# A change to a kernel

A Trainium2 kernel in raw Bass. Each change is traced through the code before it is run; then its result is given, and at the end why.

## The inputs

The reference program's inputs, by name, type and shape:

~~~text
r_dense_x: float32 [1024, 13]
r_discrete_x: int32 [1024, 26]
L0_rec_lin_emb: float32 [26, 100000, 1]
L0_rec_emb_W: float32 [26, 100000, 16]
L0_rec_dense_W: float32 [13, 1]
L0_rec_dense_b: float32 [1]
L0_rec_W1: float32 [429, 1024]
L0_rec_b1: float32 [1024]
L0_rec_bn1_g: float32 [1024]
L0_rec_bn1_b: float32 [1024]
L0_rec_W2: float32 [1024, 512]
L0_rec_b2: float32 [512]
L0_rec_bn2_g: float32 [512]
L0_rec_bn2_b: float32 [512]
L0_rec_W3: float32 [512, 256]
L0_rec_b3: float32 [256]
L0_rec_bn3_g: float32 [256]
L0_rec_bn3_b: float32 [256]
L0_rec_Wout: float32 [256, 1]
L0_rec_bout: float32 [1]
L0_rec_dense_proj: float32 [13, 16]
L0_rec_cin_W0: float32 [128, 39, 39]
L0_rec_cin_W1: float32 [128, 128, 39]
L0_rec_cin_W2: float32 [128, 128, 39]
L0_rec_cin_out_W: float32 [384, 1]
L0_rec_cin_out_b: float32 [1]
~~~

## The kernel

This version passes the check below. Parts that the changes do not touch are left out, as marked.

~~~python
import concourse.bass as bass
from concourse import mybir
from contextlib import ExitStack
import math
P = 128
B = 1024
NS = 26
ND = 13
N = NS + ND
D = 16
V = 100000
F = 128
NT = B // P
NPAIR = NT // 2
DG = 4
NG = D // DG
CW = DG * P
NCH = 2 * NG
ROT = 21
RPT = 3
KT = ROT // RPT
KR = RPT * N
KQ = 2 * N
SLOT = N + 1
XR = 2 * SLOT + 1
EW = SLOT * D
DIN = NS * D + ND
H1, H2, H3 = 1024, 512, 256
K0, K1, K2, K3 = 4, H1 // P, H2 // P, H3 // P
KLAST = DIN - (K0 - 1) * P
PW = 2 * P
ROWS = [K1, K1, K1, K2, K2, K2, K3, K3, K3, 3, K3]
AT = [sum(ROWS[:i]) for i in range(len(ROWS) + 1)]
NPRM = AT[-1]
# ... lines 35 to 41 stand in the diff
          W3, b3, g3, be3, Wout, bout, dense_proj, cin_W0, cin_W1, cin_W2, cin_out_W, cin_out_b,
          consts, out):
    fp32 = mybir.dt.float32
    fr = mybir.dt.float32r
    i32 = mybir.dt.int32
    ALU = mybir.AluOpType
    ACT = mybir.ActivationFunctionType
    AX = mybir.AxisListType
    emb_rows = emb_W.rearrange("f v d -> (f v) d")
    lin_rows = lin_emb.rearrange("f v d -> (f v) d")
    with ExitStack() as ctx:
        def sb(name, shape, dt=fp32):
            return ctx.enter_context(nc.sbuf_tensor(name, shape, dt))
        def pb(name, shape, dt=fp32):
            return ctx.enter_context(nc.psum_tensor(name, shape, dt))
# ... lines 57 to 62 stand in the diff
        scale = sb("scale", [P, K1 + K2 + K3])
        shift = sb("shift", [P, K1 + K2 + K3])
        scalars = sb("scalars", [P, 3])
# ... lines 66 to 82 stand in the diff
        dns = sb("dns", [P, NT, ND])
        L = sb("L", [P, 2, NS])
# ... lines 85 to 97 stand in the diff
        res = sb("res", [P, NT])
        with ExitStack() as early:
            def eb(name, shape, dt=fp32):
                return early.enter_context(nc.sbuf_tensor(name, shape, dt))
# ... lines 102 to 108 stand in the diff
        QL = [sb(f"QL{s}", [KR, CW], fr) for s in range(RING)]
        with ExitStack() as early:
            raw = eb("raw", [P, 2 * F * N])
        w2raw, w1raw = raw[:, 0:F * N], raw[:, F * N:2 * F * N]
        at1, at2 = K0 * H1, K0 * H1 + K2 * H3
        d1raw, d3raw, d2raw = raw[:, 0:at1], raw[:, at1:at2], raw[:, at2:at2 + K1 * H2]
        x1 = sb("x1", [P, CW])
        A1 = sb("A1", [P, K1, PW])
        A1H = sb("A1H", [P, K1, PW], fr)
        A1L = sb("A1L", [P, K1, PW], fr)
        A2, A2H, A2L = A1[:, 0:K2, :], A1H[:, 0:K2, :], A1L[:, 0:K2, :]
        A3 = sb("A3", [P, K3, NPAIR, PW])
        red = sb("red", [P, NT, P])
        redc = sb("redc", [P, P])
        psS = [pb(f"psS{s}", [P, 512]) for s in range(2)]
        psR = [pb(f"psR{s}", [P, 512]) for s in range(2)]
        psA = [pb(f"psA{s}", [P, 512]) for s in range(2)]
        psB = [pb(f"psB{s}", [P, 512]) for s in range(2)]
        idx_in = sem("idx_in")
        w2_in = sem("w2_in")
        w1_in = sem("w1_in")
        w0_in = sem("w0_in")
        prm_in = sem("prm_in")
        cst_in = sem("cst_in")
        small_in = sem("small_in")
        d1_in = sem("d1_in")
        d2_in = sem("d2_in")
        d3_in = sem("d3_in")
        emb_in = [sem(f"emb_in{p}") for p in range(2)]
        lin_in = sem("lin_in")
        out_st = sem("out_st")
        pool_step = sem("pool_step")
        pool_go = sem("pool_go")
        lin_done = sem("lin_done")
        ones_set = sem("ones_set")
        prm_ps = sem("prm_ps")
# ... lines 145 to 150 stand in the diff
        t_sb = sem("t_sb")
        sym_step = sem("sym_step")
        rotw_done = sem("rotw_done")
        rt_ps = sem("rt_ps")
        rt_hi = sem("rt_hi")
        rt_lo = sem("rt_lo")
        sel_done = sem("sel_done")
        wh_done = sem("wh_done")
        wl_done = sem("wl_done")
        prod_done = sem("prod_done")
        hi_done = sem("hi_done")
        lo_done = sem("lo_done")
        st_full = sem("st_full")
        st_free = sem("st_free")
        rot_full = sem("rot_full")
        mul_done = sem("mul_done")
        qh_done = sem("qh_done")
        ql_done = sem("ql_done")
        acc_done = sem("acc_done")
        x1_done = sem("x1_done")
# ... lines 171 to 176 stand in the diff
        fin_sb = sem("fin_sb")
# ... lines 178 to 205 stand in the diff
                         W3.rearrange("(k p) n -> p k n", p=P)).then_inc(d3_in, 16)
            sp.wait_ge(fin_sb, 1)
            sp.dma_start(out.rearrange("(p t) o -> p (t o)", t=NT), res[:, :]).then_inc(out_st, 16)
            sp.wait_ge(out_st, 16)
        @block.gpsimd
        def _(pool):
            def gather(dst, idx_col, rows, f, done):
                pool.indirect_dma_start(dst, None, rows, bass.IndirectOffsetOnAxis(ap=idx_col, axis=0),
                                        element_offset=f * V * rows.shape[1]).then_inc(done, 16)
            def gather_lin(dst):
                for p in range(2):
                    for f in range(NS):
                        gather(dst[:, p, f:f + 1], idx_lin[:, p, f:f + 1], lin_rows, f, lin_in)
            def gather_emb_next(i, copied):
                for p in range(2):
                    pool.wait_ge(emb_in[p], 16 * NS * i + 16 * NS)
                nc.gpsimd.tensor_copy(idx_emb[:, :, :], idx[:, bass.ds(2 * i + 2, 2), :]).then_inc(pool_step, 1)
                pool.wait_ge(pool_step, copied)
                for p in range(2):
                    pool.wait_ge(lo_done, 2 * i + p + 1)
                    pool.wait_ge(st_free, emptied(i, "dn", p))
# ... lines 227 to 238 left out
            with pool.Fori(1, NPAIR - 1) as i:
                gather_emb_next(i, 3 * i + 1)
                pool.wait_ge(lin_in, 2 * 16 * NS * i)
                nc.gpsimd.tensor_copy(lin[:, bass.ds(i - 1, 1), :, :].rearrange("p a t f -> p (a t) f"),
                                      L[:, :, :]).then_inc(pool_step, 1)
                nc.gpsimd.tensor_copy(idx_lin[:, :, :], idx[:, bass.ds(2 * i, 2), :]).then_inc(pool_step, 1)
                pool.wait_ge(pool_step, 3 * i + 3)
                pool.sem_inc(pool_go, 1)
                gather_lin(L)
            pool.wait_ge(lin_in, 2 * 16 * NS * (NPAIR - 1))
            nc.gpsimd.tensor_copy(lin[:, NPAIR - 2, :, :], L[:, :, :]).then_inc(lin_done, 1)
            nc.gpsimd.tensor_copy(idx_lin[:, :, :], idx[:, 2 * NPAIR - 2:2 * NPAIR, :]).then_inc(pool_step, 1)
            pool.wait_ge(pool_step, 3 * (NPAIR - 1) + 1)
            gather_lin(lin[:, NPAIR - 1, :, :])
# ... lines 253 to 288 stand in the diff
            def x_transpose(i, c):
                p, g = c // NG % 2, c % NG
                if g == 0:
# ... lines 292 to 298 stand in the diff
                for k in range(K0):
                    last = nc.tensor.transpose(ps[:, k * P:(k + 1) * P], E[t % 2][:, k * P:(k + 1) * P], ident[:, :])
                last.then_inc(st_full, 1)
            def x_copies(i, c):
                pe.wait_ge(st_free, emptied(i, "xt", c))
                ps = stage_bank(i, "x3", c)
                mm(ps[0:KR, :], sel[:, KT, :], XT[c % 2][:, :], start=True, stop=True).then_inc(st_full, 1)
            def rotate(i, c, k):
                r = KT * c + k
                if k == 0:
                    pe.wait_ge(st_free, emptied(i, "xt", c))
                if r >= 2:
                    pe.wait_ge(mul_done, KT * NCH * i + r - 1)
                mm(psR[r % 2][0:KR, :], sel[:, k, :], XT[c % 2][:, :], start=True, stop=True).then_inc(rot_full, 1)
            def products(i, c, k):
                pe.wait_ge(ql_done, KT * (NCH * i + c) + k + 1)
                ka = KQ if k == KT - 1 else KR
                q = (KT * c + k) % RING
                h, l = QH[q][:, :], QL[q][:, :]
                first, lastk = k == 0, k == KT - 1
                mm(psA[c % 2][:, :], AH[0:ka, k, :], h[0:ka, :], start=first, stop=False)
                mm(psA[c % 2][:, :], AH[0:ka, k, :], l[0:ka, :], start=False, stop=False)
                mm(psA[c % 2][:, :], AL[0:ka, k, :], h[0:ka, :], start=False, stop=lastk)
                mm(psB[c % 2][:, :], BH[:, k, :], h, start=first, stop=False)
                mm(psB[c % 2][:, :], BH[:, k, :], l, start=False, stop=False)
# ... lines 324 to 417 stand in the diff
                act.wait_ge(mul_done, KT * NCH * i + r + 1)
                copy(QH[r % RING][:, :], Q[r % 4][:, :]).then_inc(qh_done, 1)
            def empty_xt(i, c):
                copy(XT[c % 2][:, :], full(i, "xt", c)[0:XR, :]).then_inc(st_free, 1)
            def empty_x3(i, c):
                copy(X3[c % 2][:, :], full(i, "x3", c)[0:KR, :]).then_inc(st_free, 1)
# ... lines 424 to 457 stand in the diff
            act.wait_ge(d2_in, 16)
            copy(W2H[:, :, :].rearrange("p k n -> p (k n)"), d2raw).then_inc(wh_done, 1)
            act.wait_ge(d3_in, 16)
            copy(W3H[:, :, :].rearrange("p k n -> p (k n)"), d3raw).then_inc(wh_done, 1)
# ... lines 462 to 527 stand in the diff
                nc.vector.tensor_scalar(scale[:, o:o + m], prm[:, AT[3 * l + 1]:AT[3 * l + 2]], RSQ, None,
                                        ALU.mult).then_inc(aff, 1)
# ... lines 530 to 545 stand in the diff
                nc.vector.tensor_copy(E[p][:, NS * D:DIN], x)
                tt(E[p][:, (NS + 1) * D:].rearrange("b (j d) -> b j d", d=D),
                   dns[:, bass.ds(2 * i + t, 1), :].rearrange("b a j -> b j a").broadcast_to([P, ND, D]),
                   proj[:, :, :], ALU.mult).then_inc(prod_done, 1)
            def split_low(i, t):
# ... lines 551 to 557 stand in the diff
                    dve.wait_ge(st_free, emptied(i, "x3", c))
                if r >= 4:
                    dve.wait_ge(ql_done, KT * NCH * i + r - 3)
                dve.wait_ge(rot_full, KT * NCH * i + r + 1)
                tt(Q[r % 4][:, :], psR[r % 2][0:KR, :], X3[c % 2][:, :], ALU.mult).then_inc(mul_done, 1)
            def subtract(i, c, k):
                r = KT * c + k
                dve.wait_ge(qh_done, KT * NCH * i + r + 1)
                tt(QL[r % RING][:, :], Q[r % 4][:, :], QH[r % RING][:, :].bitcast(fp32),
                   ALU.subtract).then_inc(ql_done, 1)
            def chunk_products(i, c, between):
                for k in range(KT):
                    multiply(i, c, k)
                    if k:
                        subtract(i, c, k - 1)
                    between(k)
                subtract(i, c, KT - 1)
            def chunk_sum(i, c):
                dve.wait_ge(x1_done, NCH * i + c + 1)
                nc.vector.scalar_tensor_tensor(x1[:, :], psB[c % 2][:, :], prm[:, CW0:CW0 + 1], x1[:, :],
                                               ALU.add, ALU.mult).then_inc(xy_done, 1)
                dve.wait_ge(xy_done, NCH * i + c + 1)
                total = red[:, bass.ds(2 * i + c // NG, 1), :].rearrange("c a b -> c (a b)")
                part = total if c % NG == 0 else redc[:, :]
                nc.vector.tensor_reduce(part, x1[:, :].rearrange("c (d b) -> c b d", d=DG), AX.X,
                                        ALU.add).then_inc(red_done, 1)
                if c % NG:
# ... lines 585 to 602 stand in the diff
            tt(W1L[0:KLAST, K0 - 1, :], d1raw[0:KLAST, (K0 - 1) * H1:K0 * H1],
               W1H[0:KLAST, K0 - 1, :].bitcast(fp32), ALU.subtract).then_inc(wl_done, 1)
            dve.wait_ge(wh_done, 2)
            tt(W2L[:, :, :].rearrange("p k n -> p (k n)"), d2raw,
               W2H[:, :, :].rearrange("p k n -> p (k n)").bitcast(fp32), ALU.subtract).then_inc(wl_done, 1)
            dve.wait_ge(wh_done, 3)
            tt(W3L[:, :, :].rearrange("p k n -> p (k n)"), d3raw,
               W3H[:, :, :].rearrange("p k n -> p (k n)").bitcast(fp32), ALU.subtract).then_inc(wl_done, 1)
            def pair(i, final):
                for c in range(NCH):
                    t = (c + 3) // NG
# ... lines 614 to 624 stand in the diff
            pair(NPAIR - 1, True)
            dve.wait_ge(lin_done, 1)
            dve.wait_ge(lin_in, 2 * 16 * NS * NPAIR)
            nc.vector.tensor_reduce(lsum[:, :], lin[:, :, :, :].rearrange("b q t f -> b (q t) f"), AX.X,
                                    ALU.add).then_inc(aff, 1)
            tt(dlin[:, :, :], dns[:, :, :], dW[:, :].rearrange("b (a j) -> b a j", a=1).broadcast_to([P, NT, ND]),
               ALU.mult).then_inc(aff, 1)
            nc.vector.tensor_reduce(bias[:, :], scalars[:, :], AX.X, ALU.add).then_inc(aff, 1)
            dve.wait_ge(aff, steps + 3)
            nc.vector.tensor_reduce(dsum[:, :], dlin[:, :, :], AX.X, ALU.add).then_inc(aff, 1)
            dve.wait_ge(aff, steps + 4)
# ... lines 636 to 643 stand in the diff
    slot = [f if f < NS else f + 1 for f in range(N)]
    for k in range(KT + 1):
        for j in range(RPT):
            for i in range(N):
                col = k * KR + j * N + i
                rot = RPT * k + j
                if k < KT and rot == ROT - 1:
                    c[XR - 1, col] = 1.0
                    continue
                f = slot[(i + rot) % N] if k < KT else slot[i]
                c[f, col] = c[SLOT + f, col] = 1.0
    c[:, SELW:] = np.eye(P, dtype=np.float32)
# ... lines 656 to 675 left out
~~~

## The check

Each version is built for the chip and then run in the instruction-level simulator with its race detector on. The run must end, and the outputs must be finite and agree with the reference within bounds. A version can fail by a data race, a semaphore race, a deadlock, NaN or inf, wrong values, a read of memory that it has not written, or a refusal by the build. The simulator fills memory that was never written with NaN and refuses most reads of bytes that still belong to an earlier tile.

## Change 1, to the kernel above

~~~diff
--- before.py
+++ after.py
@@ -35,7 +35,15 @@
 CW0, CW1, CW2, WO = AT[9], AT[9] + 1, AT[9] + 2, AT[10]
 RSQ = 1.0 / math.sqrt(1.0 + 1e-5)
 RING = 8
-LAYER_AFTER = {3: 1, 4: 2, 5: 3}
+MP = N // 3
+PLAN = {(c, 2): ("xt", c + 2) for c in range(NCH)} | {(c, 5): ("x3", c + 2) for c in range(NCH)}
+PLAN |= {(c, 3): ("dn", (c + 2) // NG) for c in (NG - 2, 2 * NG - 2)}
+PLAN |= {(3, 0): ("out", 1, 0), (3, 3): ("out", 1, 1), (3, 4): ("out", 1, 2), (3, 6): ("out", 1, 3),
+         (4, 0): ("out", 1, 4), (4, 3): ("out", 1, 5), (4, 4): ("out", 1, 6), (4, 6): ("out", 1, 7),
+         (5, 6): ("out", 2, 0), (6, 0): ("out", 2, 1), (6, 4): ("out", 2, 2), (6, 6): ("out", 2, 3),
+         (7, 4): ("out", 3, 0), (7, 6): ("out", 3, 1)}
+SPLITS = {(4, 2): (1, 0, K1 // 2), (5, 1): (1, K1 // 2, K1 // 2), (7, 1): (2, 0, K2)}
+SW = N + ROT - 2
 TB = 12
 SELW = (KT + 1) * KR
 def build(nc, dense_x, discrete_x, lin_emb, emb_W, dense_W, dense_b, W1, b1, g1, be1, W2, b2, g2, be2,
@@ -57,6 +65,7 @@
         def sem(name):
             return ctx.enter_context(nc.semaphore(name))
         ident = sb("ident", [P, P])
+        identr = sb("identr", [P, P], fr)
         sel = sb("sel", [XR, KT + 1, KR], fr)
         ones = sb("ones", [P, 1])
         prm = sb("prm", [P, NPRM])
@@ -66,17 +75,26 @@
         bias = sb("bias", [P, 1])
         proj = sb("proj", [P, ND, D])
         dW = sb("dW", [P, ND])
+        cwH = sb("cwH", [P, 2], fr)
+        cwL = sb("cwL", [P, 2], fr)
         Vx = sb("Vx", [P, SLOT])
+        VxH = sb("VxH", [P, SLOT], fr)
+        VxL = sb("VxL", [P, SLOT], fr)
         AH = sb("AH", [KR, KT, P], fr)
         AL = sb("AL", [KR, KT, P], fr)
         BH = sb("BH", [KR, KT, P], fr)
         BL = sb("BL", [KR, KT, P], fr)
+        with ExitStack() as early:
+            C2H, C2L, C1H, C1L = [early.enter_context(nc.sbuf_tensor(name, [P, F * N], fr))
+                                  for name in ("C2H", "C2L", "C1H", "C1L")]
         W1H = sb("W1H", [P, K0, H1], fr)
         W1L = sb("W1L", [P, K0, H1], fr)
         W2H = sb("W2H", [P, K1, H2], fr)
         W2L = sb("W2L", [P, K1, H2], fr)
         W3H = sb("W3H", [P, K2, H3], fr)
         W3L = sb("W3L", [P, K2, H3], fr)
+        A0H = sb("A0H", [P, K0, PW], fr)
+        A0L = sb("A0L", [P, K0, PW], fr)
         idx = sb("idx", [P, NT, NS], i32)
         idx_emb = sb("idx_emb", [P, 2, NS], i32)
         idx_lin = sb("idx_lin", [P, 2, NS], i32)
@@ -85,13 +103,11 @@
         lin = sb("lin", [P, NPAIR, 2, NS])
         dlin = sb("dlin", [P, NT, ND])
         E = [sb(f"E{p}", [P, EW]) for p in range(2)]
-        EE = [sb(f"EE{p}", [P, D, XR]) for p in range(2)]
+        EE = [sb(f"EE{p}", [P, D, XR], fr) for p in range(2)]
         XT = [sb(f"XT{p}", [XR, CW], fr) for p in range(2)]
         X3 = [sb(f"X3{p}", [KR, CW]) for p in range(2)]
         Q = [sb(f"Q{s}", [KR, CW]) for s in range(4)]
         A0 = sb("A0", [P, K0, P])
-        A0H = sb("A0H", [P, K0, PW], fr)
-        A0L = sb("A0L", [P, K0, PW], fr)
         lsum = sb("lsum", [P, NT])
         dsum = sb("dsum", [P, NT])
         base = sb("base", [P, NT])
@@ -102,7 +118,7 @@
             cst = eb("cst", [XR, SELW])
             prm_rows = eb("prm_rows", [NPRM, P])
             T = eb("T", [P, N, SLOT])
-            sym = eb("sym", [P, N, 2 * N])
+            sym = eb("sym", [P, N * (SW + 1)])
             rotw = eb("rotw", [P, ROT, N])
             w0raw = eb("w0raw", [P, N * N])
         QH = [sb(f"QH{s}", [KR, CW], fr) for s in range(RING)]
@@ -145,6 +161,12 @@
         prm_sb = sem("prm_sb")
         aff = sem("aff")
         aff_done = sem("aff_done")
+        c2h_done = sem("c2h_done")
+        c2l_done = sem("c2l_done")
+        c1h_done = sem("c1h_done")
+        c1l_done = sem("c1l_done")
+        vh_done = sem("vh_done")
+        vl_done = sem("vl_done")
         v_ps = sem("v_ps")
         v_sb = sem("v_sb")
         t_ps = sem("t_ps")
@@ -171,6 +193,8 @@
         xy_done = sem("xy_done")
         red_done = sem("red_done")
         tot_done = sem("tot_done")
+        in_h = sem("in_h")
+        in_l = sem("in_l")
         act_h = sem("act_h")
         act_l = sem("act_l")
         fin_ps = sem("fin_ps")
@@ -178,28 +202,35 @@
         block = ctx.enter_context(nc.Block())
         jobs = [("xt", 0), ("dn", 0), ("x3", 0), ("xt", 1), ("x3", 1)]
         before = len(jobs)
-        for c in range(NCH):
-            jobs += [("xt", c + 2)] + [("dn", (c + 2) // NG)] * (c + 2 in (NG, 2 * NG)) + [("x3", c + 2)]
-            if c in LAYER_AFTER:
-                jobs += [("out", LAYER_AFTER[c], m) for m in range((K1, K2, K3)[LAYER_AFTER[c] - 1])]
+        jobs += [PLAN[c, k] for c in range(NCH) for k in range(KT) if (c, k) in PLAN]
         job = {name: n for n, name in enumerate(jobs)}
         STP = len(jobs) - before
-        assert STP % 2 == 0 and all(job[kind, n + m] == job[kind, n] + STP
-                                    for kind, n, m in (("xt", 0, NCH), ("xt", 1, NCH), ("x3", 0, NCH), ("dn", 0, 2)))
+        last_jobs = [x for x in jobs if x[0] == "out" or x[1] < (NCH if x[0] != "dn" else 2)]
+        last_job = {name: n for n, name in enumerate(last_jobs)}
+        assert STP % 2 == 0
+        assert all(job[kind, n + m] - STP <= job[kind, n]
+                   for kind, n, m in (("xt", 0, NCH), ("xt", 1, NCH), ("x3", 0, NCH), ("x3", 1, NCH), ("dn", 0, 2)))
+        def number(i, name):
+            return (last_job if isinstance(i, int) and i == NPAIR - 1 else job)[name]
         def emptied(i, *name):
-            return STP * i + job[name] + 1
+            return STP * i + number(i, name) + 1
         @block.sync
         def _(sp):
             sp.dma_start(idx[:, :, :], discrete_x.rearrange("(p t) f -> p t f", t=NT)).then_inc(idx_in, 16)
-            sp.dma_start(cst[:, :], consts[0:XR, 0:SELW]).then_inc(cst_in, 16)
-            sp.dma_start(ident[:, :], consts[:, SELW:SELW + P]).then_inc(cst_in, 16)
+            sp.dma_start(w0raw[:, :], cin_W0.rearrange("f m n -> f (m n)")).then_inc(w0_in, 16)
             sp.dma_start(w2raw, cin_W2.rearrange("g f m -> g (f m)")).then_inc(w2_in, 16)
             sp.dma_start(w1raw, cin_W1.rearrange("f c n -> f (c n)")).then_inc(w1_in, 16)
-            sp.wait_ge(v_ps, 1)
+            sp.dma_start(dns[:, :, :], dense_x.rearrange("(p t) f -> p t f", t=NT)).then_inc(small_in, 16)
+            sp.dma_start(proj[:, :, :].rearrange("p j d -> p (j d)"),
+                         dense_proj.rearrange("j d -> (j d)").partition_broadcast(P)).then_inc(small_in, 16)
+            sp.dma_start(dW[:, :], dense_W.rearrange("j o -> (j o)").partition_broadcast(P)).then_inc(small_in, 16)
+            for j, src in enumerate((dense_b, bout, cin_out_b)):
+                sp.dma_start(scalars[:, j:j + 1], src.partition_broadcast(P)).then_inc(small_in, 16)
+            sp.wait_ge(c2l_done, 4)
             sp.dma_start(d1raw[:, 0:(K0 - 1) * H1].rearrange("p (k n) -> p k n", n=H1),
                          W1[0:(K0 - 1) * P, :].rearrange("(k p) n -> p k n", p=P)).then_inc(d1_in, 16)
             sp.dma_start(d1raw[0:KLAST, (K0 - 1) * H1:K0 * H1], W1[(K0 - 1) * P:DIN, :]).then_inc(d1_in, 16)
-            sp.wait_ge(t_ps, 1)
+            sp.wait_ge(c1l_done, 3)
             sp.dma_start(d2raw.rearrange("p (k n) -> p k n", n=H2),
                          W2.rearrange("(k p) n -> p k n", p=P)).then_inc(d2_in, 16)
             sp.dma_start(d3raw.rearrange("p (k n) -> p k n", n=H3),
@@ -253,36 +284,39 @@
         @block.tensor
         def _(pe):
             mm = nc.tensor.matmul
-            pe.wait_ge(cst_in, 32)
-            pe.wait_ge(prm_in, 16 * len(ROWS))
-            nc.tensor.transpose(psS[0][:, 0:NPRM], prm_rows[:, :], ident[0:NPRM, 0:NPRM]).then_inc(prm_ps, 1)
-            pe.wait_ge(prm_sb, 1)
-            pe.wait_ge(w2_in, 16)
-            w2v = w2raw.rearrange("g (f m) -> g m f", m=N)
-            for m in range(N):
-                last = mm(psS[1][:, m:m + 1], w2v[:, m, :], prm[:, CW2:CW2 + 1], start=True, stop=True)
-            last.then_inc(v_ps, 1)
-            pe.wait_ge(v_sb, 1)
-            pe.wait_ge(w1_in, 16)
-            w1v = w1raw.rearrange("f (c n) -> f n c", n=N)
-            tb = [psA[0], psB[0], psA[1], psB[1]]
-            for n in range(N):
-                j = n % TB * SLOT
-                last = mm(tb[n // TB][:, j:j + SLOT], w1v[:, n, :], Vx[:, :], start=True, stop=True)
-            last.then_inc(t_ps, 1)
+            rt_banks = [psR[0], psR[1], psA[1], psB[1]]
             def rotations(which):
                 pe.wait_ge(rotw_done, which + 1)
                 for k in range(KT):
                     r = which * KT + k
-                    if r >= 2:
-                        pe.wait_ge(rt_lo, r - 1)
-                    nc.tensor.transpose(psR[r % 2][0:KR, 0:P],
+                    if r >= 4:
+                        pe.wait_ge(rt_lo, r - 3)
+                    nc.tensor.transpose(rt_banks[r % 4][0:KR, 0:P],
                                         rotw[:, RPT * k:RPT * k + RPT, :].rearrange("c r i -> c (r i)"),
                                         ident[:, :]).then_inc(rt_ps, 1)
+            pe.wait_ge(cst_in, 32)
+            pe.wait_ge(prm_in, 16 * len(ROWS))
+            nc.tensor.transpose(psS[0][:, 0:NPRM], prm_rows[:, :], ident[0:NPRM, 0:NPRM]).then_inc(prm_ps, 1)
             rotations(0)
-            rotations(1)
+            c2h, c2l, c1h, c1l = [x[:, :].rearrange("g (f m) -> g m f", m=N) for x in (C2H, C2L, C1H, C1L)]
+            for m in range(N):
+                if m % MP == 0:
+                    pe.wait_ge(c2l_done, m // MP + 2)
+                for w, v, first, last in ((c2h, cwH, True, False), (c2l, cwH, False, False), (c2h, cwL, False, True)):
+                    done = mm(psS[1][:, 2 * m:2 * m + 2], w[:, m, :], v[:, :], start=first, stop=last)
+            done.then_inc(v_ps, 1)
+            pe.wait_ge(vl_done, 1)
+            pe.wait_ge(rt_lo, KT)
+            tb = [psA[0], psB[0], psA[1], psB[1]]
+            for n in range(N):
+                if n % MP == 0:
+                    pe.wait_ge(c1l_done, n // MP + 1)
+                j = n % TB * SLOT
+                for w, v, first, last in ((c1h, VxH, True, False), (c1l, VxH, False, False), (c1h, VxL, False, True)):
+                    done = mm(tb[n // TB][:, j:j + SLOT], w[:, n, :], v[:, :], start=first, stop=last)
+            done.then_inc(t_ps, 1)
             def stage_bank(i, *name):
-                n = job[name]
+                n = number(i, name)
                 if n >= 2:
                     pe.wait_ge(st_free, STP * i + n - 1)
                 return psS[n % 2]
@@ -292,7 +326,8 @@
                     pe.wait_ge(lo_done, 2 * i + c // NG + 1)
                 ps = stage_bank(i, "xt", c)
                 for d in range(DG):
-                    last = nc.tensor.transpose(ps[0:XR, d * P:(d + 1) * P], EE[p][:, g * DG + d, :], ident[:, :])
+                    last = mm(ps[0:XR, d * P:(d + 1) * P], EE[p][:, g * DG + d, :], identr[:, :],
+                              start=True, stop=True)
                 last.then_inc(st_full, 1)
             def dnn_transpose(i, t):
                 ps = stage_bank(i, "dn", t)
@@ -324,94 +359,111 @@
                 last = mm(psB[c % 2][:, :], BL[:, k, :], h, start=False, stop=lastk)
                 if lastk:
                     last.then_inc(acc_done, 1)
-            def layer(i, n):
-                kk, mt = {1: (K0, K1), 2: (K1, K2), 3: (K2, K3)}[n]
+            def outputs(i, n, m):
+                kk = (K0, K1, K2)[n - 1]
                 wh, wl, xh, xl = {1: (W1H, W1L, A0H, A0L), 2: (W2H, W2L, A1H, A1L), 3: (W3H, W3L, A2H, A2L)}[n]
-                pe.wait_ge(wl_done, n)
-                pe.wait_ge(act_l, 4 * i + n + 1)
-                for m in range(mt):
-                    ps = stage_bank(i, "out", n, m)
-                    for k in range(kk):
-                        rows = KLAST if n == 1 and k == K0 - 1 else P
-                        w, v = wh[0:rows, k, m * P:(m + 1) * P], wl[0:rows, k, m * P:(m + 1) * P]
-                        mm(ps[:, 0:PW], w, xh[0:rows, k, :], start=k == 0, stop=False)
-                        mm(ps[:, 0:PW], w, xl[0:rows, k, :], start=False, stop=False)
-                        last = mm(ps[:, 0:PW], v, xh[0:rows, k, :], start=False, stop=k == kk - 1)
-                    last.then_inc(st_full, 1)
-            pe.wait_ge(sel_done, 1)
-            pe.wait_ge(rt_lo, 2 * KT)
+                if m == 0:
+                    pe.wait_ge(wl_done, n)
+                    if n == 1:
+                        pe.wait_ge(in_l, 2 * i + 2)
+                    else:
+                        pe.wait_ge(act_l, 3 * i + n)
+                ps = stage_bank(i, "out", n, m)
+                for k in range(kk):
+                    rows = KLAST if n == 1 and k == K0 - 1 else P
+                    w, v = wh[0:rows, k, m * P:(m + 1) * P], wl[0:rows, k, m * P:(m + 1) * P]
+                    mm(ps[:, 0:PW], w, xh[0:rows, k, :], start=k == 0, stop=False)
+                    mm(ps[:, 0:PW], w, xl[0:rows, k, :], start=False, stop=False)
+                    last = mm(ps[:, 0:PW], v, xh[0:rows, k, :], start=False, stop=k == kk - 1)
+                last.then_inc(st_full, 1)
+            pe.wait_ge(sel_done, 2)
             x_transpose(0, 0)
             dnn_transpose(0, 0)
             x_copies(0, 0)
             x_transpose(0, 1)
             x_copies(0, 1)
+            rotations(1)
+            pe.wait_ge(rt_lo, 2 * KT)
             for k in range(KT):
                 rotate(0, 0, k)
+            run = {"xt": x_transpose, "dn": dnn_transpose, "x3": x_copies, "out": outputs}
             def pair(i, final):
                 for c in range(NCH):
                     for k in range(KT):
                         if not (final and c + 1 == NCH):
                             rotate(i, c + 1, k)
                         products(i, c, k)
-                        if k == 2 and not (final and c + 2 >= NCH):
-                            x_transpose(i, c + 2)
-                            if c + 2 == NG or c + 2 == 2 * NG:
-                                dnn_transpose(i, (c + 2) // NG)
-                        if k == 5 and not (final and c + 2 >= NCH):
-                            x_copies(i, c + 2)
-                    if c in LAYER_AFTER:
-                        layer(i, LAYER_AFTER[c])
+                        what, *which = PLAN.get((c, k), (None,))
+                        if what == "out" or what and not (final and c + 2 >= NCH):
+                            run[what](i, *which)
+                        if final and c + 1 == NCH and k < NT - 2:
+                            if k == 0:
+                                pe.wait_ge(mul_done, KT * NT * NG)
+                            logits(psR[0], k).then_inc(fin_ps, 1)
+            def logits(bank, t):
+                for k in range(K3):
+                    mm(bank[:, t:t + 1], A3[:, k, t // 2, t % 2 * P:(t % 2 + 1) * P],
+                       prm[:, WO + k:WO + k + 1], start=k == 0, stop=False)
+                pe.wait_ge(tot_done, (t + 1) * (NG - 1))
+                return mm(bank[:, t:t + 1], red[:, t, :], ones[:, :], start=False, stop=True)
             with pe.Fori(0, NPAIR - 1) as i:
                 pair(i, False)
             pair(NPAIR - 1, True)
-            pe.wait_ge(tot_done, NT * (NG - 1))
             pe.wait_ge(st_free, emptied(NPAIR - 1, "out", 3, K3 - 1))
-            ps = psR[0]
-            for t in range(NT):
-                mm(ps[:, t:t + 1], red[:, t, :], ones[:, :], start=True, stop=False)
-                for k in range(K3):
-                    last = mm(ps[:, t:t + 1], A3[:, k, t // 2, t % 2 * P:(t % 2 + 1) * P],
-                              prm[:, WO + k:WO + k + 1], start=False, stop=k == K3 - 1)
-            last.then_inc(fin_ps, 1)
+            for t in (NT - 2, NT - 1):
+                logits(psR[1], t).then_inc(fin_ps, 1)
         @block.scalar
         def _(act):
+            act.dma_start(prm_rows[CW0:CW0 + 3, :], cin_out_W.rearrange("(m p) o -> m (p o)", p=P)).then_inc(prm_in, 16)
             rows = [b1, g1, be1, b2, g2, be2, b3, g3, be3]
             for j, src in enumerate(rows):
                 act.dma_start(prm_rows[AT[j]:AT[j + 1], :], src.rearrange("(m p) -> m p", p=P)).then_inc(prm_in, 16)
-            act.dma_start(prm_rows[CW0:CW0 + 3, :], cin_out_W.rearrange("(m p) o -> m (p o)", p=P)).then_inc(prm_in, 16)
             act.dma_start(prm_rows[WO:WO + K3, :], Wout.rearrange("(m p) o -> m (p o)", p=P)).then_inc(prm_in, 16)
-            act.dma_start(w0raw[:, :], cin_W0.rearrange("f m n -> f (m n)")).then_inc(w0_in, 16)
-            act.dma_start(dns[:, :, :], dense_x.rearrange("(p t) f -> p t f", t=NT)).then_inc(small_in, 16)
-            act.dma_start(proj[:, :, :].rearrange("p j d -> p (j d)"),
-                          dense_proj.rearrange("j d -> (j d)").partition_broadcast(P)).then_inc(small_in, 16)
-            act.dma_start(dW[:, :], dense_W.rearrange("j o -> (j o)").partition_broadcast(P)).then_inc(small_in, 16)
-            for j, src in enumerate((dense_b, bout, cin_out_b)):
-                act.dma_start(scalars[:, j:j + 1], src.partition_broadcast(P)).then_inc(small_in, 16)
+            act.dma_start(ident[:, :], consts[:, SELW:SELW + P]).then_inc(cst_in, 16)
+            act.dma_start(cst[:, :], consts[0:XR, 0:SELW]).then_inc(cst_in, 16)
             copy = nc.scalar.copy
             act.wait_ge(cst_in, 32)
+            copy(identr[:, :], ident[:, :]).then_inc(sel_done, 1)
             copy(sel[:, :, :].rearrange("r k m -> r (k m)"), cst[:, :]).then_inc(sel_done, 1)
             act.wait_ge(prm_ps, 1)
             copy(prm[:, :], psS[0][:, 0:NPRM]).then_inc(prm_sb, 1)
+            rt_banks = [psR[0], psR[1], psA[1], psB[1]]
+            def high_rotations(which):
+                for r in range(which * KT, (which + 1) * KT):
+                    act.wait_ge(rt_ps, r + 1)
+                    copy((AH, BH)[which][:, r % KT, :], rt_banks[r % 4][0:KR, 0:P]).then_inc(rt_hi, 1)
+            def high_piece(dst, src, j, done):
+                view = [x.rearrange("g (f m) -> g f m", m=N)[:, :, j * MP:(j + 1) * MP] for x in (dst, src)]
+                copy(*view).then_inc(done, 1)
+            high_rotations(0)
+            act.wait_ge(prm_sb, 1)
+            copy(cwH[:, :], prm[:, CW2:CW2 + 2]).then_inc(c2h_done, 1)
+            act.wait_ge(w2_in, 16)
+            for j in range(3):
+                high_piece(C2H[:, :], w2raw, j, c2h_done)
+            act.wait_ge(w1_in, 16)
+            high_piece(C1H[:, :], w1raw, 0, c1h_done)
             act.wait_ge(v_ps, 1)
-            act.wait_ge(prm_sb, 1)
             copy(Vx[:, N:SLOT], prm[:, CW1:CW1 + 1])
-            copy(Vx[:, 0:N], psS[1][:, 0:N]).then_inc(v_sb, 1)
+            copy(Vx[:, 0:N], psS[1][:, 0:2 * N:2]).then_inc(v_sb, 1)
+            act.wait_ge(v_sb, 1)
+            copy(VxH[:, :], Vx[:, :]).then_inc(vh_done, 1)
+            for j in (1, 2):
+                high_piece(C1H[:, :], w1raw, j, c1h_done)
             act.wait_ge(t_ps, 1)
             for j, ps in enumerate([psA[0], psB[0], psA[1], psB[1]]):
                 n = min(TB, N - j * TB)
                 last = copy(T[:, j * TB:j * TB + n, :].rearrange("c n m -> c (n m)"), ps[:, 0:n * SLOT])
             last.then_inc(t_sb, 1)
-            for r in range(2 * KT):
-                act.wait_ge(rt_ps, r + 1)
-                copy((AH, BH)[r // KT][:, r % KT, :], psR[r % 2][0:KR, 0:P]).then_inc(rt_hi, 1)
             def full(i, *name):
-                act.wait_ge(st_full, STP * i + job[name] + 1)
-                return psS[job[name] % 2]
+                n = number(i, name)
+                act.wait_ge(st_full, STP * i + n + 1)
+                return psS[n % 2]
             def split_high(i, t):
                 p = t % 2
                 act.wait_ge(emb_in[p], 16 * NS * (i + t // 2 + 1))
                 act.wait_ge(prod_done, 2 * i + t + 1)
-                nc.scalar.copy(EE[p][:, :, 0:SLOT].bitcast(fr),
+                nc.scalar.copy(EE[p][:, :, 0:SLOT],
                                E[p][:, :].rearrange("b (n d) -> b d n", d=D)).then_inc(hi_done, 1)
             def round_high(i, c, k):
                 r = KT * c + k
@@ -424,34 +476,37 @@
             def empty_dnn(i, t):
                 ps = full(i, "dn", t)
                 if t:
-                    act.wait_ge(act_l, 4 * i + t)
+                    act.wait_ge(in_l, 2 * i + t)
                 copy(A0[:, :, :].rearrange("a k b -> a (k b)"), ps[:, :]).then_inc(st_free, 1)
             def high_dnn_input(i, t):
                 p = t % 2
                 act.wait_ge(st_free, emptied(i, "dn", t))
-                copy(A0H[:, :, p * P:(p + 1) * P], A0[:, :, :]).then_inc(act_h, 1)
-            def relu(i, n):
-                mt, off = {1: (K1, 0), 2: (K2, K1), 3: (K3, K1 + K2)}[n]
-                for m in range(mt):
-                    ps = full(i, "out", n, m)
-                    dst = {1: lambda: A1[:, m, :], 2: lambda: A2[:, m, :],
-                           3: lambda: A3[:, m, bass.ds(i, 1), :].rearrange("c a b -> c (a b)")}[n]()
-                    nc.scalar.activation(dst, ps[:, 0:PW], ACT.Relu, bias=shift[:, off + m:off + m + 1],
-                                                scale=scale[:, off + m:off + m + 1]).then_inc(st_free, 1)
-                if n < 3:
-                    act.wait_ge(st_free, emptied(i, "out", n, mt - 1))
-                    src, dst = {1: (A1[:, :, :], A1H[:, :, :]), 2: (A2, A2H)}[n]
-                    copy(dst, src).then_inc(act_h, 1)
-            act.wait_ge(ones_set, 1)
+                copy(A0H[:, :, p * P:(p + 1) * P], A0[:, :, :]).then_inc(in_h, 1)
+            def relu(i, n, m):
+                o = (0, K1, K1 + K2)[n - 1] + m
+                if n == 3:
+                    dst = A3[:, m, bass.ds(i, 1), :].rearrange("c a b -> c (a b)")
+                else:
+                    dst = (A1, A2)[n - 1][:, m, :]
+                nc.scalar.activation(dst, full(i, "out", n, m)[:, 0:PW], ACT.Relu, bias=shift[:, o:o + 1],
+                                     scale=scale[:, o:o + 1]).then_inc(st_free, 1)
+            def high_activations(i, n, m0, mt):
+                act.wait_ge(st_free, emptied(i, "out", n, m0 + mt - 1))
+                src, dst = ((A1, A1H), (A2, A2H))[n - 1]
+                copy(dst[:, m0:m0 + mt, :], src[:, m0:m0 + mt, :]).then_inc(act_h, 1)
+            run = {"xt": empty_xt, "dn": empty_dnn, "x3": empty_x3, "out": relu}
+            act.wait_ge(ones_set, 2)
             split_high(0, 0)
             empty_xt(0, 0)
             empty_dnn(0, 0)
             empty_x3(0, 0)
             empty_xt(0, 1)
             empty_x3(0, 1)
-            high_dnn_input(0, 0)
+            high_rotations(1)
             for k in range(KT):
                 round_high(0, 0, k)
+                if k == 2:
+                    high_dnn_input(0, 0)
             act.wait_ge(d1_in, 32)
             copy(W1H[:, 0:K0 - 1, :].rearrange("p k n -> p (k n)"), d1raw[:, 0:(K0 - 1) * H1])
             copy(W1H[0:KLAST, K0 - 1, :], d1raw[0:KLAST, (K0 - 1) * H1:K0 * H1]).then_inc(wh_done, 1)
@@ -462,66 +517,82 @@
             act.wait_ge(aff_done, 1)
             act.wait_ge(wl_done, 3)
             def pair(i, final):
+                def empty(c, k):
+                    what, *which = PLAN.get((c, k), (None,))
+                    if what == "out" or what and not (final and c + 2 >= NCH):
+                        run[what](i, *which)
                 for c in range(NCH):
                     if c + 3 in (NG, 2 * NG) and not (final and c + 3 == 2 * NG):
                         split_high(i, (c + 3) // NG)
                     for k in range(KT):
                         if not (final and c + 1 == NCH):
                             round_high(i, c + 1, k)
-                        if k == 3 and not (final and c + 2 >= NCH):
-                            empty_xt(i, c + 2)
-                            if c + 2 in (NG, 2 * NG):
-                                empty_dnn(i, (c + 2) // NG)
-                        if k == 6 and not (final and c + 2 >= NCH):
-                            empty_x3(i, c + 2)
-                            if c + 2 in (NG, 2 * NG):
-                                high_dnn_input(i, (c + 2) // NG)
+                        if k:
+                            empty(c, k - 1)
+                        if (c, k) in SPLITS:
+                            high_activations(i, *SPLITS[c, k])
+                        if k == 5 and PLAN.get((c, 3), ("",))[0] == "dn" and not (final and c + 2 >= NCH):
+                            high_dnn_input(i, (c + 2) // NG)
                     act.wait_ge(acc_done, NCH * i + c + 1)
                     if final and c + 1 == NCH:
                         act.wait_ge(red_done, NCH * i + c)
                     copy(x1[:, :], psA[c % 2][:, :]).then_inc(x1_done, 1)
-                    if c in LAYER_AFTER:
-                        relu(i, LAYER_AFTER[c])
+                    empty(c, KT - 1)
             with act.Fori(0, NPAIR - 1) as i:
                 pair(i, False)
             pair(NPAIR - 1, True)
         @block.vector
         def _(dve):
             tt = nc.vector.tensor_tensor
-            nc.vector.memset(ones[:, :], 1.0)
+            nc.vector.memset(ones[:, :], 1.0).then_inc(ones_set, 1)
+            dve.wait_ge(ones_set, 1)
             for p in range(2):
                 nc.vector.memset(E[p][:, DIN:SLOT * D - ND * D], 0.0)
-                last = nc.vector.memset(EE[p][:, :, XR - 1:XR], 1.0)
+                last = nc.vector.tensor_copy(EE[p][:, :, XR - 1:XR], ones[:, :].rearrange("p (a b) -> p a b", a=1).broadcast_to([P, D, 1]))
             last.then_inc(ones_set, 1)
             def rotations(which, src):
-                n = 4 * which
-                for h in range(2):
-                    last = tt(sym[:, :, h * N:(h + 1) * N], src, src.rearrange("c m n -> c n m"), ALU.add)
-                last.then_inc(sym_step, 1)
-                dve.wait_ge(sym_step, n + 1)
+                n = 2 * which
                 if which:
                     dve.wait_ge(rt_ps, KT)
-                flat = sym[:, :, :].rearrange("c m n -> c (m n)")
-                for k in range(ROT - 1):
-                    last = nc.vector.tensor_copy(rotw[:, k, :], flat[:, k:k + (2 * N + 1) * (N - 1) + 1:2 * N + 1])
+                view = sym[:, 0:N * SW].rearrange("c (m n) -> c m n", n=SW)
+                turned = src.rearrange("c m n -> c n m")
+                tt(view[:, :, 0:N], src, turned, ALU.add)
+                tt(view[:, :, N:SW], src[:, :, 0:SW - N], turned[:, :, 0:SW - N], ALU.add).then_inc(sym_step, 1)
+                dve.wait_ge(sym_step, n + 1)
+                nc.vector.tensor_copy(rotw[:, 0:ROT - 1, :],
+                                      sym[:, :].rearrange("c (i j) -> c j i", j=SW + 1)[:, 0:ROT - 1, :])
+                if which:
+                    last = nc.vector.tensor_copy(rotw[:, ROT - 1, :], T[:, :, N])
+                else:
+                    last = nc.vector.memset(rotw[:, ROT - 1, :], 0.0)
                 last.then_inc(sym_step, 1)
-                if which:
-                    nc.vector.tensor_copy(rotw[:, ROT - 1, :], T[:, :, N]).then_inc(sym_step, 1)
-                else:
-                    nc.vector.memset(rotw[:, ROT - 1, :], 0.0).then_inc(sym_step, 1)
-                dve.wait_ge(sym_step, n + 3)
-                nc.vector.tensor_scalar(rotw[:, 0, :], rotw[:, 0, :], 0.5, None, ALU.mult).then_inc(sym_step, 1)
-                dve.wait_ge(sym_step, n + 4)
-                nc.vector.tensor_copy(dlin[:, 0, 0:1], ones[:, :]).then_inc(rotw_done, 1)
-            def low_weights(r0, r1):
-                for r in range(r0, r1):
+                dve.wait_ge(sym_step, n + 2)
+                nc.vector.tensor_scalar(rotw[:, 0, :], rotw[:, 0, :], 0.5, None, ALU.mult).then_inc(rotw_done, 1)
+            rt_banks = [psR[0], psR[1], psA[1], psB[1]]
+            def low_rotations(which):
+                lo, hi = ((AL, AH), (BL, BH))[which]
+                for r in range(which * KT, (which + 1) * KT):
                     dve.wait_ge(rt_hi, r + 1)
-                    lo, hi = ((AL, AH), (BL, BH))[r // KT]
-                    tt(lo[:, r % KT, :], psR[r % 2][0:KR, 0:P], hi[:, r % KT, :].bitcast(fp32),
+                    tt(lo[:, r % KT, :], rt_banks[r % 4][0:KR, 0:P], hi[:, r % KT, :].bitcast(fp32),
                        ALU.subtract).then_inc(rt_lo, 1)
+            def low_piece(lo, src, hi, j, done):
+                view = [x.rearrange("g (f m) -> g f m", m=N)[:, :, j * MP:(j + 1) * MP] for x in (lo, src, hi)]
+                tt(view[0], view[1], view[2].bitcast(fp32), ALU.subtract).then_inc(done, 1)
             dve.wait_ge(w0_in, 16)
             rotations(0, w0raw[:, :].rearrange("c (m n) -> c m n", n=N))
-            dve.wait_ge(prm_sb, 1)
+            low_rotations(0)
+            dve.wait_ge(c2h_done, 1)
+            tt(cwL[:, :], prm[:, CW2:CW2 + 2], cwH[:, :].bitcast(fp32), ALU.subtract).then_inc(c2l_done, 1)
+            for j in range(3):
+                dve.wait_ge(c2h_done, j + 2)
+                low_piece(C2L[:, :], w2raw, C2H[:, :], j, c2l_done)
+            dve.wait_ge(c1h_done, 1)
+            low_piece(C1L[:, :], w1raw, C1H[:, :], 0, c1l_done)
+            dve.wait_ge(vh_done, 1)
+            tt(VxL[:, :], Vx[:, :], VxH[:, :].bitcast(fp32), ALU.subtract).then_inc(vl_done, 1)
+            for j in (1, 2):
+                dve.wait_ge(c1h_done, j + 1)
+                low_piece(C1L[:, :], w1raw, C1H[:, :], j, c1l_done)
             o = 0
             steps = 0
             for l, m in enumerate((K1, K2, K3)):
@@ -530,16 +601,10 @@
                 dve.wait_ge(aff, steps + 1)
                 tt(shift[:, o:o + m], prm[:, AT[3 * l]:AT[3 * l + 1]], scale[:, o:o + m], ALU.mult).then_inc(aff, 1)
                 dve.wait_ge(aff, steps + 2)
-                tt(shift[:, o:o + m], shift[:, o:o + m], prm[:, AT[3 * l + 2]:AT[3 * l + 3]],
-                   ALU.add).then_inc(aff, 1)
-                steps += 3
+                last = tt(shift[:, o:o + m], shift[:, o:o + m], prm[:, AT[3 * l + 2]:AT[3 * l + 3]], ALU.add)
+                last.then_inc(aff_done if l == 2 else aff, 1)
+                steps += 3 if l < 2 else 2
                 o += m
-            dve.wait_ge(aff, steps)
-            nc.vector.tensor_copy(dlin[:, 1, 0:1], ones[:, :]).then_inc(aff_done, 1)
-            low_weights(0, KT)
-            dve.wait_ge(t_sb, 1)
-            rotations(1, T[:, :, 0:N])
-            low_weights(KT, 2 * KT)
             def dense_parts(i, t):
                 p = t % 2
                 x = dns[:, bass.ds(2 * i + t, 1), :].rearrange("b a j -> b (a j)")
@@ -551,7 +616,7 @@
                 p = t % 2
                 dve.wait_ge(hi_done, 2 * i + t + 1)
                 tt(EE[p][:, :, SLOT:2 * SLOT], E[p][:, :].rearrange("b (n d) -> b d n", d=D),
-                   EE[p][:, :, 0:SLOT], ALU.subtract).then_inc(lo_done, 1)
+                   EE[p][:, :, 0:SLOT].bitcast(fp32), ALU.subtract).then_inc(lo_done, 1)
             def multiply(i, c, k):
                 r = KT * c + k
                 if k == 0:
@@ -585,18 +650,21 @@
                     dve.wait_ge(red_done, NCH * i + c + 1)
                     tt(total, total, redc[:, :], ALU.add).then_inc(tot_done, 1)
             def low_dnn_input(i, t):
-                p = t % 2
-                dve.wait_ge(act_h, 4 * i + t + 1 + (2 if t == 2 else 0))
-                s = slice(p * P, (p + 1) * P)
-                tt(A0L[:, :, s], A0[:, :, :], A0H[:, :, s].bitcast(fp32), ALU.subtract).then_inc(act_l, 1)
-            def low_layer(i, n):
-                dve.wait_ge(act_h, 4 * i + 2 + n)
-                x, h, l = {1: (A1[:, :, :], A1H[:, :, :], A1L[:, :, :]), 2: (A2, A2H, A2L)}[n]
-                tt(l, x, h.bitcast(fp32), ALU.subtract).then_inc(act_l, 1)
+                dve.wait_ge(in_h, 2 * i + t + 1)
+                s = slice(t % 2 * P, (t % 2 + 1) * P)
+                tt(A0L[:, :, s], A0[:, :, :], A0H[:, :, s].bitcast(fp32), ALU.subtract).then_inc(in_l, 1)
+            def low_activations(i, piece, n, m0, mt):
+                dve.wait_ge(act_h, 3 * i + piece + 1)
+                x, h, l = ((A1, A1H, A1L), (A2, A2H, A2L))[n - 1]
+                tt(l[:, m0:m0 + mt, :], x[:, m0:m0 + mt, :], h[:, m0:m0 + mt, :].bitcast(fp32),
+                   ALU.subtract).then_inc(act_l, 1)
             dve.wait_ge(small_in, 6 * 16)
             dense_parts(0, 0)
             split_low(0, 0)
-            chunk_products(0, 0, lambda k: low_dnn_input(0, 0) if k == 2 else None)
+            dve.wait_ge(t_sb, 1)
+            rotations(1, T[:, :, 0:N])
+            low_rotations(1)
+            chunk_products(0, 0, lambda k: low_dnn_input(0, 0) if k == 3 else None)
             dve.wait_ge(wh_done, 1)
             tt(W1L[:, 0:K0 - 1, :].rearrange("p k n -> p (k n)"), d1raw[:, 0:(K0 - 1) * H1],
                W1H[:, 0:K0 - 1, :].rearrange("p k n -> p (k n)").bitcast(fp32), ALU.subtract)
@@ -614,11 +682,16 @@
                     if c + 3 in (NG, 2 * NG) and not (final and t == 2):
                         dense_parts(i, t)
                         split_low(i, t)
-                    if not (final and c + 1 == NCH):
-                        l = LAYER_AFTER.get(c - 1, 3)
-                        chunk_products(i, c + 1, lambda k: low_layer(i, l) if k == 2 and l < 3 else None)
-                    if c + 2 in (NG, 2 * NG) and not (final and c + 2 >= NCH):
-                        low_dnn_input(i, (c + 2) // NG)
+                    def between(k):
+                        if (c, k) in SPLITS:
+                            low_activations(i, list(SPLITS).index((c, k)), *SPLITS[c, k])
+                        if k == 6 and PLAN.get((c, 3), ("",))[0] == "dn" and not (final and c + 2 >= NCH):
+                            low_dnn_input(i, (c + 2) // NG)
+                    if final and c + 1 == NCH:
+                        for k in range(KT):
+                            between(k)
+                    else:
+                        chunk_products(i, c + 1, between)
                     chunk_sum(i, c)
             with dve.Fori(0, NPAIR - 1) as i:
                 pair(i, False)
@@ -636,8 +709,10 @@
             nc.vector.scalar_tensor_tensor(base[:, :], lsum[:, :], bias[:, 0:1], dsum[:, :], ALU.add,
                                            ALU.add).then_inc(aff, 1)
             dve.wait_ge(aff, steps + 5)
-            dve.wait_ge(fin_ps, 1)
-            tt(res[:, :], psR[0][:, 0:NT], base[:, :], ALU.add).then_inc(fin_sb, 1)
+            dve.wait_ge(fin_ps, NT - 2)
+            tt(res[:, 0:NT - 2], psR[0][:, 0:NT - 2], base[:, 0:NT - 2], ALU.add)
+            dve.wait_ge(fin_ps, NT)
+            tt(res[:, NT - 2:NT], psR[1][:, NT - 2:NT], base[:, NT - 2:NT], ALU.add).then_inc(fin_sb, 1)
 def _consts():
     import numpy as np
     c = np.zeros((P, SELW + P), np.float32)
~~~

### Trace

1. The hunks in order.
- Constants: `LAYER_AFTER` goes. `MP`=13, `PLAN`, `SPLITS`, `SW`=58 come.
- SBUF: `identr`, `cwH/cwL`, `VxH/VxL` are new. `C2H..C1L` lie under W1H..W3L and A0H/A0L, which move next to W3L. `EE` becomes float32r and `sym` shrinks.
- Semaphores: `c2h/c2l/c1h/c1l_done`, `vh/vl_done`, `in_h`, `in_l`.
- Job numbering: `number`, `last_jobs`.
- SP and ACT: loads change queue, and the raw-buffer waits change.
- PE: split-precision V and T products, four rotation banks, outputs spread over k, early logits.
- ACT: pieces, `relu` per m, `high_activations`.
- DVE: new `rotations`, pieces, `between`, a final add in two parts.

2. SBUF space. Small tensors through VxL: 512+512+3744+4+188+56+56+12+4+832+52+16+480 = 6468. AH..BL add 14336, giving 20804. Weights and A0H/A0L add 81920, giving 102724. idx, idx_emb, idx_lin, dns, L, lin and dlin add 3120; E 5120; EE 10368; XT and X3 8192; Q 8192; A0 2048; four [P,8] tensors 128. That gives 139892. QH/QL add 32768 and raw 39936: 212596. The Trainium skill gives about 208 KiB usable. It fits by about 240 bytes. Padding each tensor to 32 bytes would add 204 and still fit. Coarser padding would be a risk that the code does not show.

3. Overlay of the C tiles: 4 × 19968 = 79872 bytes, under 81920 bytes of weights and A0H/A0L, so `idx` is not touched. Is a C tile still read when W1H is written? PE's last C read raises `t_ps`. ACT waits for it before `t_sb`, and writes A0H and W1H later. DVE writes W1L and A0L after its `t_sb` wait. Ordered.

4. Raw overlay. d1raw covers elements 0..4095, inside w2raw. SP waits `c2l_done` 4: cwL gives 1 and the three pieces give 4. Each piece follows ACT's read through `c2h_done`. d3raw (4096..5119) and d2raw (5120..9215) reach w1raw and wait `c1l_done` 3, the last piece. Closed.

5. Early tiles under QH/QL: 3744+512+6240+9204+3276+6084 = 29060, below 32768. rotations(1) now runs after split_low. Can QH or QL overwrite T or rotw too soon? The first QH write needs `mul_done` 1. DVE multiplies only after `low_rotations(1)`, which waited `rt_hi` 14, so after every PE read of rotw. Closed.

6. `sym`: the row is 58 wide and columns 39..57 repeat 0..18. `rotw[k][i]` reads i·59+k, with maximum 38·59+19 = 2261, below the 2262 written, and i+k ≤ 57 stays in the row. It yields s[i,(i+k)%39]. `sym_step` reaches 1, 2, 3, 4 against waits 1, 2, 3, 4. The second rotw write waits `rt_ps` 7.

7. Rotation banks. r=4 reuses psR[0] after `rt_lo` 1. ACT reads bank r+1 while DVE reads bank r, which are different banks. The T products write psA[1]/psB[1] after `rt_lo` 7. In r=7..13 the banks held T, and `rotw_done` 2 follows `t_sb`. Then `rt_lo` 14 precedes rotate(0,0,0).

8. V and T. PE waits `c2l_done` 2, 3, 4 at m=0, 13, 26 and `c1l_done` 1, 2, 3. Each column pair runs start, middle, stop without interleaving. The Trainium skill says a new first matmul clears bits, not data, so finished columns in the bank survive. V uses columns 0, 2, ..., 76, which ACT reads by `0:2*N:2`. Column CW2+1 = 46 = WO exists among 47. DVE waits `vh_done`, and VxH waits `v_sb`. ACT raises `c1h_done` 1 before waiting `v_ps`, so DVE's order C1L piece 0, VxL, pieces 1 and 2 has no cycle.

9. float32r operands. EE gets high parts from an ACT copy, low parts from a DVE subtract, and the last column from a tensor_copy of `ones` after `ones_set` 1; ACT waits 2. `identr` is written before `sel_done` 1, and PE waits 2. Every byte of EE has a writer before the matmul.

10. Load counts: prm_in 1+9+1 = 11, cst_in 2, small_in 3+3 = 6. All match their waits.

11. Job numbers: xt0 0, dn0 1, x30 2, xt1 3, x31 4. The loop runs from xt2 5 to xt4 9, dn1 10, x34 11, o10 12, o13 17, o14 18, o17 23, xt7 24, x37 25, o20 26, o21 27, xt8 28, dn2 29, o22 30, x38 31, o23 32, xt9 33, o30 34, x39 35, o31 36. STP = 32. Is `emptied(i,"xt",0)` wrong, since xt8−32 = −4? For i=1 it would be 33, the emptying of o23, after xt8, but `pair` never waits for it. For x3,1 it waits 37, o31, which ACT empties at the end of the previous pair without needing the next pair's multiply. No cycle.

12. Last pair: xt8, xt9, x38, x39 and dn2 are dropped, so o21 27, o22 28, o23 29, o30 30, o31 31. PE and ACT both use `number`, parity alternates, and the final wait is 96+32 = 128. It matches.

13. Cross waits in the loop. PE at (4,0) needs job 16 emptied; ACT does it at c=3, k=6. PE at (4,2) needs job 17, emptied after x1, whose `acc_done` PE already gave. At (3,0) PE waits `in_l` 2i+2. DVE gives it at c=2, k=6, after ACT's `in_h` at k=5, after `empty_dnn` at k=4, after PE's dn1 at (2,3). No cycle.

14. Activations. SPLITS (4,2) needs o13, emptied at the end of c=3. (5,1) needs o17, and (7,1) needs o23. `act_l` becomes 3i+1, 3i+2, 3i+3; outputs 2 wait 3i+2 and outputs 3 wait 3i+3. A2 shares A1: relu(2,0) follows PE's `act_l` wait, so DVE has read A1. A2H is written after the st_full of o23, so PE has read A1H. Next pair's relu(1,0) follows `act_l` 3i+3. Final DVE still calls `between` at c=7.

15. XT[c%2] is refilled after PE's job (c,2), past rotates of chunk c. QH[r%8] is refilled after rot_full r, past products r−8.

16. Logits. `mul_done` 7·8·4 = 224 is the total of multiplies, so DVE has left both psR banks. t=0..5 read A3 of pairs 0..2 and need `tot_done` 18, met by pair 2. t=6, 7 use psR[1] after `st_free` 128. DVE reads psR[0] at fin_ps 6, and psR[1] at 8.

17. `aff`: 3+3+2 = 8 = steps, and the ninth goes to `aff_done`. Later waits are 11, 12, 13. Consistent.

18. No fault was found. The riskiest access is ACT's W1H write over C2H, closed by the `t_ps` wait. The remaining risk is the narrow SBUF total and unseen lines. The forecast is a pass.

Verdict before the run: it passes the check (chance of passing: 82 in 100).

### Result

The version passed the check.

## Why change 1 passed

A near version deadlocked:

~~~text
DeadlockException: Deadlock detected!
simulate(): machine quiescent with 27 timeline(s) still parked — deadlock:
  core 0 I-1373: parked on SemWait { wait: SyncWait { sync_type: semaphore, id: 133, ant_name: Some("rotw_done"), wait_mode: sem_ge_imm, wait_value: Some(2), wait_reg: None }, receive_overhead_ns: 12 }
  core 0 I-320: parked on SemWait { wait: SyncWait { sync_type: semaphore, id: 142, ant_name: Some("lo_done"), wait_mode: sem_ge_imm, wait_value: Some(2), wait_reg: None }, receive_overhead_ns: 8 }
[cut]
~~~

From that version to this one:

~~~diff
--- before.py
+++ after.py
@@ -552,5 +552,5 @@
             last.then_inc(ones_set, 1)
             def rotations(which, src):
-                n = 3 * which
+                n = 2 * which
                 if which:
                     dve.wait_ge(rt_ps, KT)
~~~

The tightest place is the count of `sym_step` in the rewritten `rotations`. Each call now increments it twice: once after the two adds into `sym`, once after `rotw[:, ROT - 1, :]`. The final `tensor_scalar` increments `rotw_done` instead.

With `n = 2 * which`, the first call waits for 1 and 2. The second waits for 3 and 4, which its own increments reach. Each wait therefore means that the preceding stage has finished.

The near version had `n = 3 * which`. Its second call reaches 3 after its adds but waits for 4. The increment that would give 4 stands behind that wait on the same DVE queue, so the wait can never end. `rotw_done` stays at 1, and the message shows I-1373 parked on `rotw_done` 2, PE's `pe.wait_ge(rotw_done, which + 1)` in `rotations(1)`.

I-320, parked on `lo_done` 2, is likely Pool's `pool.wait_ge(lo_done, 2 * i + p + 1)`, starved because DVE never reaches the next `split_low`. The printed part of the message does not show the `sym_step` wait itself.

The rule comes from the code: a base carried between calls must equal the increments that one call makes. The kernel before the change made four per call and used `n = 4 * which`.

On a chip. No chip run of this version is shown, and a pass in the simulator leaves that open.

The trace in hindsight. The forecast was right. Step 6 decided it: `sym_step` reaches 1, 2, 3, 4 against waits for the same values. Step 8 is false where it says "Column CW2+1 = 46 = WO": `AT[9]` is 42, so `CW2` is 44 and `WO` is 45. The column exists among 47 either way. Step 7 is false where it says "In r=7..13 the banks held T": only psA[1] and psB[1] of the four did; psR[0] and psR[1] never held T. The total of 212596 bytes in step 2 and the job numbers in steps 11 and 12 recount correctly. The pass settles the doubt about space in step 2 and about unseen lines in step 18 for the check only.

To carry over. When a helper that is called more than once with a semaphore base loses or gains an increment, recount the increments per call and compare them with the base multiplier, running the second call by hand.
